# A change to a kernel

A Trainium2 kernel in raw Bass. Each change is traced through the code before it is run; then its result is given, and at the end why.

## The inputs

From the reference program:

~~~python
kernel_name = 'mk_xattn_ffn_d2_seqx_r8_a6c5c4'
~~~

The reference program's inputs, by name, type and shape:

~~~text
x: float32 [4, 256, 256]
ctx_2048: float32 [4, 256, 256]
itok_BxS_0_1023: int32 [4, 256]
mask_BxSxS2_ff0: float32 [4, 256, 256]
L0_xattn_wq: float32 [256, 256]
L0_xattn_bq: float32 [256]
L0_xattn_wk: float32 [256, 256]
L0_xattn_bk: float32 [256]
L0_xattn_wv: float32 [256, 256]
L0_xattn_bv: float32 [256]
L0_xattn_wo: float32 [256, 256]
L0_xattn_bo: float32 [256]
L0_ffn_Wg: float32 [8, 256, 256]
L0_ffn_Wu: float32 [8, 256, 256]
L0_ffn_Wd: float32 [8, 256, 256]
L0_ffn_Wr: float32 [256, 8]
L0_ffn_temperature: float32 [1]
L1_xattn_W_kvc: float32 [256, 64]
L1_xattn_W_dq: float32 [256, 96]
L1_xattn_W_uq: float32 [96, 2048]
L1_xattn_W_qr: float32 [96, 1024]
L1_xattn_W_uk: float32 [64, 2048]
L1_xattn_W_kr: float32 [64, 64]
L1_xattn_W_uv: float32 [64, 2048]
L1_xattn_W_o: float32 [2048, 256]
L1_ffn_ln1_w: float32 [256]
L1_ffn_ln2_w: float32 [256]
L1_ffn_Wq: float32 [256, 4096]
L1_ffn_Wk: float32 [256, 512]
L1_ffn_Wv: float32 [256, 512]
L1_ffn_Wo: float32 [4096, 256]
L1_ffn_Wr: float32 [256, 32]
L1_ffn_expert_bias: float32 [32]
L1_ffn_Wg: float32 [32, 256, 128]
L1_ffn_Wu: float32 [32, 256, 128]
L1_ffn_Wd: float32 [32, 128, 256]
L1_ffn_Wsg: float32 [256, 128]
L1_ffn_Wsu: float32 [256, 128]
L1_ffn_Wsd: float32 [128, 256]
~~~

## The kernel

This version passes the check below. Parts that the changes do not touch are left out, as marked.

~~~python
import math
from contextlib import ExitStack
import concourse.bass as bass
from concourse import mybir
F32 = mybir.dt.float32
F32R = mybir.dt.float32r
BF16 = mybir.dt.bfloat16
I32 = mybir.dt.int32
ALU = mybir.AluOpType
ACT = mybir.ActivationFunctionType
AX_X = mybir.AxisListType.X
P = 128
B, S, D = 4, 256, 256
TOK = B * S
NT = TOK // P
KD = D // P
MAGIC = 1.5 * 2.0 ** 23
NEG = -1e30
class Env:
    def __init__(self, nc, ctx, dram):
        self.nc, self.ctx, self.dram = nc, ctx, dram
        self.stage_ctx, self.stage_sems = ctx, []
    def sb(self, name, shape, dt=F32, ctx=None):
        return (ctx or self.ctx).enter_context(self.nc.sbuf_tensor(name, shape, dt))
    def sem(self, name):
        handle = self.stage_ctx.enter_context(self.nc.semaphore(name))
        self.stage_sems.append(handle)
        return handle
    def stage(self, build):
        with ExitStack() as self.stage_ctx:
# ... lines 31 to 33 left out
            runs, first = [], numbers[0]
            for a, b in zip(numbers, numbers[1:] + [None]):
                if b != a + 1:
                    runs.append(range(first, a + 1))
                    first = b
            with self.nc.Block() as block:
                @block.sync
                def _(sp):
                    for run in runs:
                        sp.sem_clear(run)
def tokens(t):
    return slice(t * P, (t + 1) * P)
def wait_from_one(eng, sem, value):
    if not isinstance(value, int) or value > 0:
        eng.wait_ge(sem, value)
def split3(pe, out, a, b, start, stop):
    (ah, al), (bh, bl) = a, b
# ... lines 51 to 56 stand in the diff
        sb = lambda n, s, d=F32: env.sb(f"{tag}_{n}", s, d, mem)
        self.stats = sb("bn_stats", [P, NT, 6])
        self.moments = sb("moments", [P, NT, 2])
        self.square = sb("square", [P, D]) if rms_weight is not None else None
        self.var_eps = sb("var_eps", [P, NT])
        self.rstd = sb("rstd", [P, NT])
        self.xn = sb("xn", [P, NT, D]) if dst is None else dst
        s = lambda n: env.sem(f"{tag}_{n}")
        self.s_stats, self.s_moments, self.s_var = s("stats_done"), s("moments_done"), s("var_done")
        self.s_rstd, self.s_xn = s("rstd_done"), s("xn_ready")
        self.s_tr, self.s_hi, self.s_lo = s("xT_in_psum"), s("xT_hi_ready"), s("xT_lo_ready")
    def scalar_stats(self, act):
        for t in range(NT):
            if t:
                act.wait_ge(self.s_stats, t)
            act.activation(self.square[:], self.e.x[:, t, :], ACT.Square,
                           accum_out=self.moments[:, t, 0:1]).then_inc(self.s_stats, 1)
    def vector_normalise(self, dve, kept=None):
        x = self.e.x
        if self.rms is None:
# ... lines 77 to 82 left out
            dve.tensor_scalar(self.var_eps[:], self.moments[:, :, 1], 1e-5, None, ALU.add).then_inc(self.s_var, 1)
        else:
            dve.wait_ge(self.s_stats, NT)
            dve.tensor_scalar(self.var_eps[:], self.moments[:, :, 0], 1.0 / D, 1e-5,
                              ALU.mult, ALU.add).then_inc(self.s_var, 1)
# ... lines 88 to 90 left out
        for t in range(NT):
            if self.rms is None:
                dve.tensor_scalar(self.xn[:, t, :], x[:, t, :], self.moments[:, t, 0:1], self.rstd[:, t:t + 1],
                                  ALU.subtract, ALU.mult).then_inc(self.s_xn, 1)
# ... lines 95 to 100 left out
    def tensor_transpose(self, pe, banks):
        for b in range(B):
# ... lines 103 to 106 left out
            for k in range(KD):
                for t in range(2):
                    last = pe.transpose(bank[:, k, t, :], self.xn[:, 2 * b + t, k * P:(k + 1) * P], self.e.ident[:])
            last.then_inc(self.s_tr, 1)
    def scalar_hi(self, act, banks, hi):
        for b in range(B):
            act.wait_ge(self.s_tr, b + 1)
            act.activation(hi[:, :, b * S:(b + 1) * S], banks[b % 2][:].rearrange("p (k q) -> p k q", k=KD),
                           ACT.Copy).then_inc(self.s_hi, 1)
    def vector_lo(self, dve, banks, hi, lo):
        for b in range(B):
            dve.wait_ge(self.s_hi, b + 1)
            cols = slice(b * S, (b + 1) * S)
            dve.tensor_tensor(lo[:, :, cols], banks[b % 2][:].rearrange("p (k q) -> p k q", k=KD),
                              hi[:, :, cols].bitcast(F32), ALU.subtract).then_inc(self.s_lo, 1)
# ... lines 122 to 125 left out
class Quant:
    def __init__(self, env, tag, mem, n):
        self.n = n
        self.scale, self.inv = env.sb(f"{tag}_scale", [P, n], F32, mem), env.sb(f"{tag}_inv", [P, n], F32, mem)
        self.work = env.sb(f"{tag}_work", [P, n, D], F32, mem)
        self.whole = env.sb(f"{tag}_whole", [P, n, D], BF16, mem)
        self.stepped, self.ready = env.sem(f"{tag}_stepped"), env.sem(f"{tag}_ready")
    def run(self, dve, rows):
        n = self.n
        dve.tensor_reduce(self.scale[:], rows, AX_X, ALU.max, apply_absolute_value=True).then_inc(self.stepped, 1)
        dve.wait_ge(self.stepped, 1)
        dve.tensor_scalar(self.scale[:], self.scale[:], 1.0 / QMAX, QEPS, ALU.mult, ALU.max).then_inc(self.stepped, 1)
        dve.wait_ge(self.stepped, 2)
        dve.reciprocal(self.inv[:], self.scale[:]).then_inc(self.stepped, 1)
# ... lines 140 to 147 left out
def quantised_attention(env):
    nc, dram, x = env.nc, env.dram, env.x
    bank = env.bank
    with ExitStack() as mem:
        sb = lambda n, s, d=F32: env.sb(f"qa_{n}", s, d, mem)
        sem = lambda n: env.sem(f"qa_{n}")
# ... lines 154 to 167 left out
        with ExitStack() as prep:
            sp_ = lambda n, s, d=F32: env.sb(f"qa_{n}", s, d, prep)
            norm = Norm(env, "qa", prep)
# ... lines 171 to 177 left out
            s_hi, s_lo, s_ones = sem("hi_ready"), sem("lo_ready"), sem("ones_ready")
            s_diag, s_rows, s_rowc = sem("diag_ready"), sem("w_rows_in_psum"), sem("w_rows_copied")
            s_wTp, s_wT, s_xTp, s_xT = sem("wT_in_psum"), sem("wT_ready"), sem("xqT_in_psum"), sem("xqT_ready")
            s_kv, s_kvc, s_q, s_qs, s_qb = (sem(n) for n in (
# ... lines 182 to 262 left out
        with ExitStack() as loop:
# ... lines 264 to 268 left out
            prob = sl("prob", [P, 4, 2, S])
            nmax, rsum, rinv = sl("nmax", [P, 4, 2]), sl("rsum", [P, 4, 2]), sl("rinv", [P, 4, 2])
            pT = sl("pT", [P, 2, HG0, S])
# ... lines 272 to 274 left out
            s_T, s_Ta, s_Tv = sem("qk_T_in_psum"), sem("q_and_low_keys_copied"), sem("high_keys_copied")
            s_s, s_sm, s_max, s_exp, s_inv = (sem(n) for n in (
                "scores_in_psum", "scores_masked", "max_ready", "exp_ready", "row_inverse_ready"))
            s_pT, s_pTa, s_pTv = sem("pT_in_psum"), sem("pT_copied_by_scalar"), sem("pT_copied_by_vector")
            s_o, s_oc, s_oT, s_done = sem("oT_in_psum"), sem("oT_copied"), sem("o_in_psum"), sem("o_ready")
# ... lines 280 to 302 left out
            def _(act):
                act.wait_ge(s_mask, 16)
                act.wait_ge(s_zero, 2)
                with act.Fori(0, B) as b:
                    with act.Fori(0, NG0) as g:
# ... lines 308 to 316 left out
                        for u in range(4):
                            act.wait_ge(s_max, 4 * it + u + 1)
                            for j in range(2):
                                act.activation(prob[:, u, j, :], prob[:, u, j, :], ACT.Exp, bias=nmax[:, u, j:j + 1],
                                               accum_out=rsum[:, u, j:j + 1]).then_inc(s_exp, 1)
# ... lines 322 to 407 left out
        with ExitStack() as fin:
# ... lines 409 to 411 left out
            s_oTp, s_oT2, s_y, s_ys, s_add = (sem(n) for n in (
# ... lines 413 to 447 left out
I = 128
CH = 512
NC = TOK // CH
RW = 33
def experts(env, tag, layer):
# ... lines 453 to 457 left out
    WCOLS = 2 * KD * I + D
    with ExitStack() as mem:
        sb = lambda n, s, d=F32: env.sb(f"{tag}_{n}", s, d, mem)
        sem = lambda n: env.sem(f"{tag}_{n}")
        rms_w = sb("rms_w", [P, D]) if layer else None
        norm = Norm(env, tag, mem, rms_w)
        h_hi, h_lo = sb("h_hi", [P, KD, TOK], F32R), sb("h_lo", [P, KD, TOK], F32R)
# ... lines 465 to 475 left out
        w_hi = [sb(f"w_hi{j}", [P, WCOLS], F32R) for j in range(2)]
        w_lo = [sb(f"w_lo{j}", [P, WCOLS], F32R) for j in range(2)]
# ... lines 478 to 490 left out
        s_const, s_wr, s_stage = sem("const_loaded"), sem("wr_split"), [sem(f"stage_loaded{j}") for j in range(2)]
# ... lines 492 to 495 left out
        s_hi, s_lo = sem("unit_hi_ready"), sem("unit_lo_ready")
# ... lines 497 to 500 left out
        s_add, s_twice = sem("residual_added"), sem("input_added_again")
        Y = env.bank[0:4]
# ... lines 503 to 655 left out
            def step(ins):
                steps[0] += 1
                ins.then_inc(s_wpart, 1)
                dve.wait_ge(s_wpart, steps[0])
# ... lines 660 to 776 left out
HG = 4
NG = H1 // HG
FW = KVC + RD
def latent_attention(env):
    nc, dram, x = env.nc, env.dram, env.x
    with ExitStack() as mem:
        sb = lambda n, s, d=F32: env.sb(f"la_{n}", s, d, mem)
        sem = lambda n: env.sem(f"la_{n}")
        bank = env.bank
# ... lines 786 to 791 left out
        bias = sb("bias", [P, NT, S], BF16)
# ... lines 793 to 797 left out
        s_val, s_qcp, s_qch, s_qcl = (sem(n) for n in ("vals_ready", "q_cT_in_psum", "q_cT_hi_ready", "q_cT_lo_ready"))
# ... lines 799 to 803 left out
        s_q, s_qc, s_rot, s_roped = sem("q_in_psum"), sem("q_copied"), sem("q_rotated"), sem("q_roped")
        s_qT, s_qTh, s_qTl = sem("qT_in_psum"), sem("qT_hi_ready"), sem("qT_lo_ready")
        s_s, s_max, s_exp, s_inv, s_prob = (sem(n) for n in (
            "scores_in_psum", "max_ready", "exp_ready", "row_inverse_ready", "prob_ready"))
        s_pT, s_pTh, s_pTl = sem("pT_in_psum"), sem("pT_hi_ready"), sem("pT_lo_ready")
        s_o, s_oh, s_ol = sem("oT_in_psum"), sem("oT_hi_ready"), sem("oT_lo_ready")
        s_y, s_add = sem("y_in_psum"), sem("residual_added")
        half = RD // 2
        SCALE = 1.0 / math.sqrt(HD1 + RD)
        with ExitStack() as prep:
            sb = lambda n, s, d=F32: env.sb(f"la_{n}", s, d, prep)
            norm = Norm(env, "la", prep)
# ... lines 816 to 824 left out
            h_hi, h_lo = sb("h_hi", [P, KD, TOK], F32R), sb("h_lo", [P, KD, TOK], F32R)
# ... lines 826 to 879 left out
            def _(dve):
# ... lines 881 to 901 left out
                for t in range(2):
                    cs = lambda v, lo, n: v[:, t, lo:lo + n].unsqueeze(1).broadcast_to([P, B, n])
# ... lines 904 to 924 left out
                for n in range(2):
                    dve.wait_ge(s_kTh, n + 1)
                    cols = slice(n * 512, (n + 1) * 512)
                    dve.tensor_tensor(kT_lo[:, cols], bank[4 + n][:], kT_hi[:, cols].bitcast(F32),
                                      ALU.subtract).then_inc(s_kTl, 1)
                for c in range(2):
                    dve.wait_ge(s_qch, c + 1)
                    cols = slice(c * 512, (c + 1) * 512)
# ... lines 933 to 937 left out
            def _(pe):
# ... lines 939 to 974 left out
                for c in range(2):
                    pe.wait_ge(norm.s_lo, 2 * c + 2)
                    cols = slice(c * 512, (c + 1) * 512)
# ... lines 978 to 986 left out
        sb = lambda n, s, d=F32: env.sb(f"la_{n}", s, d, mem)
# ... lines 988 to 990 left out
        rot_a, rot_b = sb("rot_a", [P, 2, HG, RD]), sb("rot_b", [P, 2, HG, RD])
        qT_hi, qT_lo = sb("qT_hi", [P, 2, HG, P], F32R), sb("qT_lo", [P, 2, HG, P], F32R)
        prob = sb("prob", [P, 4, 2, S])
        nmax, rsum, rinv = sb("nmax", [P, 4, 2]), sb("rsum", [P, 4, 2]), sb("rinv", [P, 4, 2])
        pT_hi, pT_lo = sb("pT_hi", [P, 2, HG, S], F32R), sb("pT_lo", [P, 2, HG, S], F32R)
        oT_hi, oT_lo = sb("oT_hi", [P, HG, S], F32R), sb("oT_lo", [P, HG, S], F32R)
# ... lines 997 to 1021 left out
        def _(act):
            with act.Fori(0, B * NG) as it:
# ... lines 1024 to 1030 left out
                for u in range(4):
                    act.wait_ge(s_max, 4 * it + u + 1)
                    for j in range(2):
                        act.activation(prob[:, u, j, :], bank[4 + u][:, j * S:(j + 1) * S], ACT.Exp,
                                       bias=nmax[:, u, j:j + 1], accum_out=rsum[:, u, j:j + 1]).then_inc(s_exp, 1)
# ... lines 1036 to 1044 left out
        def _(dve):
            with dve.Fori(0, B) as b:
                with dve.Fori(0, NG) as g:
                    it = b * NG + g
                    for t in range(2):
                        dve.wait_ge(s_qc, 2 * it + t + 1)
                        cs = lambda v, lo, n: v[:, t, lo:lo + n].unsqueeze(1).broadcast_to([P, HG, n])
# ... lines 1052 to 1054 left out
                        dve.tensor_tensor(rot_b[:, t, :, half:], q[:, t, :, KVC:KVC + half], cs(key_sin, half, half),
                                          ALU.mult).then_inc(s_rot, 1)
                    for t in range(2):
                        dve.wait_ge(s_qTh, 2 * it + t + 1)
                        dve.tensor_tensor(qT_lo[:, t], bank[2 + t][:].rearrange("p (h n) -> p h n", h=HG),
                                          qT_hi[:, t].bitcast(F32), ALU.subtract).then_inc(s_qTl, 1)
                    def inverse(u):
                        dve.wait_ge(s_exp, 8 * it + 2 * u + 2)
                        dve.reciprocal(rinv[:, u, :], rsum[:, u, :]).then_inc(s_inv, 1)
                    def pT_low(u):
                        dve.wait_ge(s_pTh, 4 * it + u + 1)
                        dve.tensor_tensor(pT_view(pT_lo, u), bank[2 + u % 2][:].rearrange("p (k j n) -> p k j n", k=2, j=2),
                                          pT_view(pT_hi, u).bitcast(F32), ALU.subtract).then_inc(s_pTl, 1)
                    for u in range(4):
                        dve.wait_ge(s_s, 4 * it + u + 1)
                        dve.tensor_reduce(nmax[:, u, :], bank[4 + u][:].rearrange("p (j n) -> p j n", j=2), AX_X,
                                          ALU.max, negate=True).then_inc(s_max, 1)
# ... lines 1072 to 1076 left out
                    for j in range(2):
                        dve.wait_ge(s_oh, 2 * it + j + 1)
                        dve.tensor_tensor(oT_lo[:, 2 * j:2 * j + 2, :], bank[j][:].rearrange("p (h n) -> p h n", h=2),
                                          oT_hi[:, 2 * j:2 * j + 2, :].bitcast(F32), ALU.subtract).then_inc(s_ol, 1)
                    dve.wait_ge(s_y, it + 1)
                    rows2 = x[:, bass.ds(2 * b, 2), :]
                    dve.tensor_tensor(rows2, bank[4][:].rearrange("p (t d) -> p t d", t=2), rows2,
                                      ALU.add).then_inc(s_add, 1)
            dve.wait_ge(s_add, B * NG + 1)
        @block.tensor
        def _(pe):
            with pe.Fori(0, B) as b:
                with pe.Fori(0, NG) as g:
                    it = b * NG + g
                    pe.wait_ge(s_slot, 3 * b + 3)
                    cols = bass.ts(b, S)
                    pe.wait_ge(s_ol, 2 * it + 1)
                    for t in range(2):
                        last = split3(pe, bank[t][:], (qs_hi[:, tokens(t)], qs_lo[:, tokens(t)]),
                                      (wa_hi[:].rearrange("p h f -> p (h f)")[:, bass.ts(g, 512)],
                                       wa_lo[:].rearrange("p h f -> p (h f)")[:, bass.ts(g, 512)]), True, True)
                        last.then_inc(s_q, 1)
                    for t in range(2):
                        pe.wait_ge(s_roped, 2 * it + t + 1)
                        for h in range(HG):
                            last = pe.transpose(bank[2 + t][:, h * P:(h + 1) * P], q[:, t, h, :], env.ident[:])
                        last.then_inc(s_qT, 1)
                    pe.wait_ge(s_add, it + 1)
                    for u in range(4):
                        t, p = u // 2, u % 2
                        pe.wait_ge(s_qTl, 2 * it + t + 1)
                        for j in range(2):
                            h = 2 * p + j
                            out = bank[4 + u][:, j * S:(j + 1) * S]
                            split3(pe, out, (qT_hi[:, t, h, :], qT_lo[:, t, h, :]), (kT_hi[:, cols], kT_lo[:, cols]),
                                   True, False)
                            last = pe.matmul(out, env.ident_bf[:], bias[:].rearrange("p t n -> p (t n)")[:, bass.ds(b * 2 * S + t * S, S)],
                                             start=False, stop=True, skip_group_check=True)
                        last.then_inc(s_s, 1)
                    for u in range(4):
                        pe.wait_ge(s_prob, 4 * it + u + 1)
# ... lines 1118 to 1120 left out
                        for k in range(2):
                            for j in range(2):
                                last = pe.transpose(view[:, k, j, :], prob[:, u, j, k * P:(k + 1) * P], env.ident[:])
                        last.then_inc(s_pT, 1)
                    for p in range(2):
                        pe.wait_ge(s_pTl, 4 * it + 3 + p)
                        for k in range(2):
                            for part in (pT_hi, pT_lo):
                                last = pe.matmul(bank[p][:], vs[:, k, :],
                                                 part[:, k, 2 * p:2 * p + 2, :].rearrange("p h n -> p (h n)"),
                                                 start=k == 0 and part is pT_hi, stop=k == 1 and part is pT_lo)
                        last.then_inc(s_o, 1)
                    for t in range(2):
                        for h in range(HG):
                            if t == 0 and h % 2 == 0:
                                pe.wait_ge(s_ol, 2 * it + h // 2 + 2)
                            head = bass.ds(g * HG * D + h * D, D)
                            last = split3(pe, bank[4][:, t * D:(t + 1) * D], (oT_hi[:, h, tokens(t)], oT_lo[:, h, tokens(t)]),
                                          (c_hi[:].rearrange("p h d -> p (h d)")[:, head],
                                           c_lo[:].rearrange("p h d -> p (h d)")[:, head]), h == 0, h == HG - 1)
                    last.then_inc(s_y, 1)
# ... lines 1142 to 1147 stand in the diff
    half = HD // 2
    bank = env.bank
# ... lines 1150 to 1161 stand in the diff
                sp.dma_start(rms_w[:], dram["ln1_rows"]).then_inc(s_w, 16)
            @block.gpsimd
            def _(pool):
                pool.tensor_copy(env.x_in[:], x[:]).then_inc(s_keep, 1)
                layer_norm.gpsimd_rstd(pool)
                norm.gpsimd_rstd(pool)
            @block.scalar
            def _(act):
# ... lines 1170 to 1175 stand in the diff
                dve.wait_ge(s_w, 16)
# ... lines 1177 to 1182 stand in the diff
        cos, sin = sb("cos", [P, 2, HD]), sb("sin", [P, 2, HD])
        causal = sb("causal", [P, P], BF16)
        stage_w, stage_wo = sb("stage_w", [P, KD, QKV]), sb("stage_wo", [P, REP, D])
        w_hi, w_lo = sb("w_hi", [P, KD, QKV], F32R), sb("w_lo", [P, KD, QKV], F32R)
# ... lines 1187 to 1193 stand in the diff
        nmax, rsum, rinv = sb("nmax", [P, REP, 2]), sb("rsum", [P, REP, 2]), sb("rinv", [P, REP, 2])
        pT = sb("pT", [P, REP, S + P])
# ... lines 1196 to 1224 stand in the diff
                sp.dma_start(dst[:], dram[name]).then_inc(s_const, 16)
# ... lines 1226 to 1401 stand in the diff
        env.x = env.sb("x", [P, NT, D])
        env.x_in = env.sb("x_in", [P, NT, D])
        env.ident, env.ident_bf = env.sb("ident", [P, P]), env.sb("ident_bf", [P, P], BF16)
        env.minus_half = env.sb("minus_half", [P, NT])
        env.bank = [ctx.enter_context(nc.psum_tensor(f"bank{i}", [P, 512], F32)) for i in range(8)]
        s_in, s_out, s_half = env.sem("inputs_loaded"), env.sem("out_stored"), env.sem("minus_half_ready")
        with nc.Block() as block:
            @block.sync
            def _(sp):
                sp.dma_start(env.x[:], dram["x"]).then_inc(s_in, 16)
                sp.dma_start(env.ident[:], dram["ident"]).then_inc(s_in, 16)
                sp.dma_start(env.ident_bf[:], dram["ident_bf"]).then_inc(s_in, 16)
                sp.wait_ge(s_in, 48)
            @block.gpsimd
            def _(pool):
                pool.memset(env.minus_half[:], -0.5).then_inc(s_half, 1)
# ... lines 1418 to 1420 left out
        if "B" in stages:
# ... lines 1422 to 1424 left out
        if "D" in stages:
# ... lines 1426 to 1428 left out
        with nc.Block() as block:
            @block.sync
            def _(sp):
                sp.dma_start(out, env.x[:]).then_inc(s_out, 16)
                sp.wait_ge(s_out, 16)
def rows(v, n=128):
    import numpy as np
    return np.broadcast_to(v, (n,) + v.shape)
def layout(i):
# ... lines 1438 to 1444 left out
    d["ident"] = np.eye(P, dtype=np.float32)
    d["ident_bf"] = np.eye(P).astype(bf)
# ... lines 1447 to 1449 left out
    d["f0_weights"] = c(np.stack([unit_weights(g[e][:, f], u[e][:, f], w[e][f]) for e in range(8)
                                  for f in (slice(0, 128), slice(128, 256))]))
# ... lines 1452 to 1492 left out
def rotary(width):
    import numpy as np
    half = width // 2
# ... lines 1496 to 1499 left out
    cos, sin = np.cos(ang.astype(np.float64)), np.sin(ang.astype(np.float64))
    return lay(cos, cos), lay(-sin, sin)
def kernel(**inputs):
# ... lines 1503 to 1507 left out
    dram = {k[3:]: nc.dram_tensor(k, v.shape, mybir.dt.from_np(v.dtype), kind="ExternalInput").ap()
# ... lines 1509 to 1514 left out
~~~

## The check

Each version is built for the chip and then run in the instruction-level simulator with its race detector on. The run must end, and the outputs must be finite and agree with the reference within bounds. A version can fail by a data race, a semaphore race, a deadlock, NaN or inf, wrong values, a read of memory that it has not written, or a refusal by the build. The simulator fills memory that was never written with NaN and refuses most reads of bytes that still belong to an earlier tile.

## Change 1, to the kernel above

~~~diff
--- before.py
+++ after.py
@@ -51,6 +51,19 @@
     pe.matmul(out, ah, bh, start=start, stop=False, skip_group_check=True)
     pe.matmul(out, ah, bl, start=False, stop=False, skip_group_check=True)
     return pe.matmul(out, al, bh, start=False, stop=stop, skip_group_check=True)
+class Group:
+    def __init__(self, n, outer, inner):
+        self.n, self.outer, self.inner = n, outer, inner
+def pipelined(eng, outer, inner, begin, step, finish):
+    begin(Group(0, 0, 0))
+    with eng.Fori(0, outer - 1) as o:
+        with eng.Fori(0, inner - 1) as i:
+            step(Group(o * inner + i, o, i), Group(o * inner + i + 1, o, i + 1), False)
+        step(Group(o * inner + inner - 1, o, inner - 1), Group(o * inner + inner, o + 1, 0), True)
+    last = outer - 1
+    with eng.Fori(0, inner - 1) as i:
+        step(Group(last * inner + i, last, i), Group(last * inner + i + 1, last, i + 1), False)
+    finish(Group(outer * inner - 1, last, inner - 1))
 class Norm:
     def __init__(self, env, tag, mem, rms_weight=None, dst=None):
         self.e, self.tag, self.rms = env, tag, rms_weight
@@ -1142,6 +1155,7 @@
 NKV, REP, HD = 4, 8, 128
 QKV = (REP + 2) * HD
 NR = REP + 1
+TURNS = [(), (0, 1), (2, 3), (4, 5), (6,), (7,)]
 def grouped_attention(env):
     nc, dram, x = env.nc, env.dram, env.x
     SCALE = 1.0 / math.sqrt(HD)
@@ -1150,12 +1164,12 @@
     with ExitStack() as mem:
         sb = lambda n, s, d=F32: env.sb(f"ga_{n}", s, d, mem)
         sem = lambda n: env.sem(f"ga_{n}")
-        h_hi, h_lo = sb("h_hi", [P, KD, TOK], F32R), sb("h_lo", [P, KD, TOK], F32R)
+        h_hi, h_lo = sb("h_hi", [P, KD, TOK + S], F32R), sb("h_lo", [P, KD, TOK + S], F32R)
         with ExitStack() as prep:
             rms_w = env.sb("ga_rms_w", [P, D], F32, prep)
             layer_norm = Norm(env, "ga_ln", prep, dst=x)
             norm = Norm(env, "ga", prep, rms_w)
-            s_w, s_keep = sem("norm_weight_loaded"), sem("input_kept")
+            s_w, s_keep, s_again = sem("norm_weight_loaded"), sem("input_kept"), sem("first_batch_again")
             block = prep.enter_context(nc.Block())
             @block.sync
             def _(sp):
@@ -1170,6 +1184,8 @@
                 act.wait_ge(layer_norm.s_xn, NT)
                 norm.scalar_stats(act)
                 norm.scalar_hi(act, bank[0:2], h_hi)
+                act.activation(h_hi[:, :, TOK:], h_hi[:, :, 0:S].bitcast(F32), ACT.Copy).then_inc(s_again, 1)
+                act.wait_ge(s_again, 1)
             @block.vector
             def _(dve):
                 layer_norm.vector_normalise(dve, s_keep)
@@ -1177,6 +1193,8 @@
                 norm.vector_normalise(dve)
                 norm.vector_lo(dve, bank[0:2], h_hi, h_lo)
                 dve.wait_ge(norm.s_lo, B)
+                dve.tensor_copy(h_lo[:, :, TOK:], h_lo[:, :, 0:S]).then_inc(s_again, 1)
+                dve.wait_ge(s_again, 1)
             @block.tensor
             def _(pe):
                 norm.tensor_transpose(pe, bank[0:2])
@@ -1187,7 +1205,8 @@
         wo_hi, wo_lo = sb("wo_hi", [P, REP, D], F32R), sb("wo_lo", [P, REP, D], F32R)
         hs_hi, hs_lo = sb("hs_hi", [P, KD, S], F32R), sb("hs_lo", [P, KD, S], F32R)
         qkv = sb("qkv", [P, 2, QKV])
-        rot_a, rot_b = sb("rot_a", [P, NR, HD]), sb("rot_b", [P, NR, HD])
+        val = sb("val", [P, 2, HD])
+        rot = sb("rot", [P, NR, HD])
         roped = sb("roped", [P, 2, NR, HD])
         T_hi, T_lo = sb("T_hi", [P, NR, S], F32R), sb("T_lo", [P, NR, S], F32R)
         prob = sb("prob", [P, REP, P + S])
@@ -1196,29 +1215,21 @@
         oT_hi, oT_lo = sb("oT_hi", [P, REP, S], F32R), sb("oT_lo", [P, REP, S], F32R)
         s_const, s_stage, s_stwo = sem("constants_loaded"), sem("w_loaded"), sem("wo_loaded")
         s_whi, s_wlo = sem("w_hi_ready"), sem("w_lo_ready")
+        s_wohi, s_wolo = sem("wo_hi_ready"), sem("wo_lo_ready")
         s_hs = sem("batch_slot_ready")
         s_q, s_qc, s_rot, s_rope = sem("qkv_in_psum"), sem("qkv_copied"), sem("qkv_rotated"), sem("qkv_roped")
+        s_val = sem("values_ready")
         s_T, s_Th, s_Tl = sem("T_in_psum"), sem("T_hi_ready"), sem("T_lo_ready")
         s_s, s_max, s_exp, s_inv, s_prob = (sem(n) for n in (
             "scores_in_psum", "max_ready", "exp_ready", "row_inverse_ready", "prob_ready"))
         s_pT, s_pTc = sem("pT_in_psum"), sem("pT_copied")
         s_o, s_oh, s_ol = sem("oT_in_psum"), sem("oT_hi_ready"), sem("oT_lo_ready")
         s_y, s_add = sem("y_in_psum"), sem("residual_added")
-        CHUNKS = [(0, 512), (512, 512), (1024, 256)]
+        CHUNKS = [(1024, 256), (0, 512), (512, 512)]
         NCH = len(CHUNKS)
+        TILE_COLS = ((0, slice(0, P)), (1, slice(P, P + S)))
+        Y = bank[7]
         block = mem.enter_context(nc.Block())
-        def pT_copy(act, it, h):
-            act.wait_ge(s_pT, REP * it + h + 1)
-            act.activation(pT[:, h, :], bank[2 + h % 2][:, 0:S + P], ACT.Copy).then_inc(s_pTc, 1)
-        def turn(pe, it, h):
-            pe.wait_ge(s_prob, 2 * (REP * it + h) + 2)
-            if h == 0:
-                pe.wait_ge(s_Tl, 5 * it + 5)
-            if h >= 2:
-                pe.wait_ge(s_pTc, REP * it + h - 1)
-            for block_at, src in ((0, 0), (P, P), (S, S)):
-                last = pe.transpose(bank[2 + h % 2][:, block_at:block_at + P], prob[:, h, src:src + P], env.ident[:])
-            last.then_inc(s_pT, 1)
         @block.sync
         def _(sp):
             for dst, name in ((cos, "ga_cos"), (sin, "ga_sin"), (causal, "causal")):
@@ -1226,176 +1237,266 @@
             sp.dma_start(stage_w[:], dram["ga_w"][0]).then_inc(s_stage, 16)
             sp.dma_start(stage_wo[:], dram["ga_wo"][0]).then_inc(s_stwo, 16)
             with sp.Fori(0, NKV - 1) as g:
-                sp.wait_ge(s_whi, 2 * g + 1)
-                sp.wait_ge(s_wlo, 2 * g + 1)
+                sp.wait_ge(s_whi, NCH * g + NCH)
+                sp.wait_ge(s_wlo, NCH * g + NCH)
                 sp.dma_start(stage_w[:], dram["ga_w"][g + 1]).then_inc(s_stage, 16)
-                sp.wait_ge(s_whi, 2 * g + 2)
-                sp.wait_ge(s_wlo, 2 * g + 2)
+                sp.wait_ge(s_wohi, g + 1)
+                sp.wait_ge(s_wolo, g + 1)
                 sp.dma_start(stage_wo[:], dram["ga_wo"][g + 1]).then_inc(s_stwo, 16)
         @block.gpsimd
         def _(pool):
-            with pool.Fori(0, NKV) as g:
-                pool.wait_ge(s_whi, 2 * g + 1)
-                pool.tensor_tensor(w_lo[:], stage_w[:], w_hi[:].bitcast(F32), ALU.subtract).then_inc(s_wlo, 1)
-                pool.wait_ge(s_whi, 2 * g + 2)
-                pool.tensor_tensor(wo_lo[:], stage_wo[:], wo_hi[:].bitcast(F32), ALU.subtract).then_inc(s_wlo, 1)
-                with pool.Fori(0, B) as b:
-                    it = g * B + b
-                    for t in range(2):
-                        pool.wait_ge(s_rot, 6 * it + 3 * t + 3)
-                        pool.tensor_tensor(roped[:, t], rot_a[:], rot_b[:], ALU.add).then_inc(s_rope, 1)
-                    for h in range(REP):
-                        pool.wait_ge(s_inv, REP * it + h + 1)
-                        for t, cols in ((0, slice(0, P)), (1, slice(P, P + S))):
-                            n = cols.stop - cols.start
-                            pool.tensor_tensor(prob[:, h, cols], prob[:, h, cols],
-                                               rinv[:, h, t:t + 1].broadcast_to([P, n]),
-                                               ALU.mult).then_inc(s_prob, 1)
+            def wo_low(g):
+                pool.wait_ge(s_wohi, g + 1)
+                pool.tensor_tensor(wo_lo[:], stage_wo[:], wo_hi[:].bitcast(F32), ALU.subtract).then_inc(s_wolo, 1)
+            def normalise(n):
+                for h in range(REP):
+                    pool.wait_ge(s_inv, REP * n + h + 1)
+                    for t, cols in TILE_COLS:
+                        pool.tensor_tensor(prob[:, h, cols], prob[:, h, cols],
+                                           rinv[:, h, t:t + 1].broadcast_to([P, cols.stop - cols.start]),
+                                           ALU.mult).then_inc(s_prob, 1)
+            def keep_values(n):
+                pool.wait_ge(s_qc, 2 * NCH * n + 2 * NCH)
+                wait_from_one(pool, s_o, 4 * n)
+                pool.tensor_copy(val[:], qkv[:, :, NR * HD:]).then_inc(s_val, 1)
+            def step(cur, nxt, edge):
+                keep_values(nxt.n)
+                normalise(nxt.n)
+                if edge:
+                    wo_low(nxt.outer)
+            keep_values(0)
+            wo_low(0)
+            normalise(0)
+            pipelined(pool, NKV, B, lambda first: None, step, lambda last: None)
         @block.scalar
         def _(act):
-            with act.Fori(0, NKV) as g:
-                act.wait_ge(s_add, B * g + 1)
+            def w_high(g):
                 act.wait_ge(s_stage, 16 * g + 16)
-                act.activation(w_hi[:], stage_w[:], ACT.Copy).then_inc(s_whi, 1)
+                wait_from_one(act, s_q, 2 * NCH * B * g)
+                for lo, w in CHUNKS:
+                    act.activation(w_hi[:, :, lo:lo + w], stage_w[:, :, lo:lo + w], ACT.Copy).then_inc(s_whi, 1)
+            def wo_high(g):
                 act.wait_ge(s_stwo, 16 * g + 16)
-                act.activation(wo_hi[:], stage_wo[:], ACT.Copy).then_inc(s_whi, 1)
-                with act.Fori(0, B) as b:
-                    it = g * B + b
-                    for t in range(2):
-                        for n, (lo, w) in enumerate(CHUNKS):
-                            act.wait_ge(s_q, 2 * NCH * it + NCH * t + n + 1)
-                            act.activation(qkv[:, t, lo:lo + w], bank[(NCH * t + n) % 2][:, 0:w],
-                                           ACT.Copy).then_inc(s_qc, 1)
-                    act.wait_ge(s_T, 5 * it + 1)
-                    act.activation(T_hi[:, REP, :], bank[2][:, 0:S], ACT.Copy).then_inc(s_Th, 1)
-                    for n in range(4):
-                        act.wait_ge(s_T, 5 * it + n + 2)
-                        act.activation(T_hi[:, 2 * n:2 * n + 2, :], bank[3 - n % 2][:].rearrange("p (h n) -> p h n", h=2),
-                                       ACT.Copy, scale=SCALE).then_inc(s_Th, 1)
-                    for h in range(REP):
-                        act.wait_ge(s_max, 2 * (REP * it + h) + 2)
-                        for t, cols in ((0, slice(0, P)), (1, slice(P, P + S))):
-                            act.activation(prob[:, h, cols], bank[4 + h % 4][:, t * S:t * S + (t + 1) * P], ACT.Exp,
-                                           bias=nmax[:, h, t:t + 1], accum_out=rsum[:, h, t:t + 1]).then_inc(s_exp, 1)
-                        if h >= 3:
-                            pT_copy(act, it, h - 3)
-                    for h in range(REP - 3, REP):
-                        pT_copy(act, it, h)
-                    for p in range(4):
-                        act.wait_ge(s_o, 4 * it + p + 1)
-                        act.activation(oT_hi[:, 2 * p:2 * p + 2, :], bank[p % 2][:].rearrange("p (h n) -> p h n", h=2),
-                                       ACT.Copy).then_inc(s_oh, 1)
+                wait_from_one(act, s_y, B * g)
+                act.activation(wo_hi[:], stage_wo[:], ACT.Copy).then_inc(s_wohi, 1)
+            def project(n, m):
+                t, (lo, w) = m // NCH, CHUNKS[m % NCH]
+                act.wait_ge(s_q, 2 * NCH * n + m + 1)
+                if m == 0:
+                    wait_from_one(act, s_val, n)
+                act.activation(qkv[:, t, lo:lo + w], bank[m % 2][:, 0:w], ACT.Copy).then_inc(s_qc, 1)
+            def pT_copy(n, h):
+                act.wait_ge(s_pT, REP * n + h + 1)
+                act.activation(pT[:, h, :], bank[2 + h % 2][:, 0:S + P], ACT.Copy).then_inc(s_pTc, 1)
+            def outputs(n):
+                for p in range(4):
+                    act.wait_ge(s_o, 4 * n + p + 1)
+                    act.activation(oT_hi[:, 2 * p:2 * p + 2, :], bank[p % 2][:].rearrange("p (h n) -> p h n", h=2),
+                                   ACT.Copy).then_inc(s_oh, 1)
+            def turned(n):
+                act.wait_ge(s_T, 5 * n + 1)
+                act.activation(T_hi[:, REP, :], bank[2][:, 0:S], ACT.Copy).then_inc(s_Th, 1)
+                for i in range(4):
+                    act.wait_ge(s_T, 5 * n + i + 2)
+                    act.activation(T_hi[:, 2 * i:2 * i + 2, :], bank[3 - i % 2][:].rearrange("p (h n) -> p h n", h=2),
+                                   ACT.Copy, scale=SCALE).then_inc(s_Th, 1)
+            def exps(n):
+                for h in range(REP):
+                    act.wait_ge(s_max, 2 * (REP * n + h) + 2)
+                    for t, cols in TILE_COLS:
+                        act.activation(prob[:, h, cols], bank[4 + h % 4][:, t * S:t * S + (t + 1) * P], ACT.Exp,
+                                       bias=nmax[:, h, t:t + 1], accum_out=rsum[:, h, t:t + 1]).then_inc(s_exp, 1)
+            def begin(first):
+                w_high(0)
+                for m in range(2 * NCH):
+                    project(0, m)
+                wo_high(0)
+                turned(0)
+                exps(0)
+            def step(cur, nxt, edge):
+                if edge:
+                    w_high(nxt.outer)
+                for m in range(2 * NCH):
+                    project(nxt.n, m)
+                    for h in TURNS[m]:
+                        pT_copy(cur.n, h)
+                outputs(cur.n)
+                turned(nxt.n)
+                exps(nxt.n)
+                if edge:
+                    wo_high(nxt.outer)
+            def finish(last):
+                for h in range(REP):
+                    pT_copy(last.n, h)
+                outputs(last.n)
+            pipelined(act, NKV, B, begin, step, finish)
         @block.vector
         def _(dve):
-            dve.memset(nmax[:, 0, :], 0.0).then_inc(s_ol, 1)
-            dve.memset(nmax[:, 1, :], 0.0).then_inc(s_add, 1)
-            dve.wait_ge(s_const, 48)
-            with dve.Fori(0, NKV) as g:
-                with dve.Fori(0, B) as b:
-                    it = g * B + b
-                    dve.wait_ge(s_add, it + 1)
-                    dve.tensor_copy(hs_hi[:], h_hi[:, :, bass.ts(b, S)]).then_inc(s_hs, 1)
-                    dve.tensor_copy(hs_lo[:], h_lo[:, :, bass.ts(b, S)]).then_inc(s_hs, 1)
+            def w_low(g):
+                for n, (lo, w) in enumerate(CHUNKS):
+                    dve.wait_ge(s_whi, NCH * g + n + 1)
+                    dve.tensor_tensor(w_lo[:, :, lo:lo + w], stage_w[:, :, lo:lo + w], w_hi[:, :, lo:lo + w].bitcast(F32),
+                                      ALU.subtract).then_inc(s_wlo, 1)
+            def batch_slot(n, b):
+                wait_from_one(dve, s_q, 2 * NCH * n)
+                dve.tensor_copy(hs_hi[:], h_hi[:, :, bass.ds(b * S, S)]).then_inc(s_hs, 1)
+                dve.tensor_copy(hs_lo[:], h_lo[:, :, bass.ds(b * S, S)]).then_inc(s_hs, 1)
+            def rope(n):
+                for t in range(2):
+                    dve.wait_ge(s_qc, 2 * NCH * n + NCH * t + NCH)
+                    q3 = qkv[:, t, 0:NR * HD].rearrange("p (h f) -> p h f", h=NR)
+                    cs = lambda v, lo, w: v[:, t, lo:lo + w].unsqueeze(1).broadcast_to([P, NR, w])
+                    dve.tensor_tensor(roped[:, t], q3, cs(cos, 0, HD), ALU.mult).then_inc(s_rot, 1)
+                    dve.tensor_tensor(rot[:, :, 0:half], q3[:, :, half:], cs(sin, 0, half), ALU.mult).then_inc(s_rot, 1)
+                    dve.tensor_tensor(rot[:, :, half:], q3[:, :, 0:half], cs(sin, half, half), ALU.mult).then_inc(s_rot, 1)
+                    dve.wait_ge(s_rot, 6 * n + 3 * t + 3)
+                    dve.tensor_tensor(roped[:, t], roped[:, t], rot[:], ALU.add).then_inc(s_rope, 1)
+            def outputs_low(n):
+                for p in range(4):
+                    dve.wait_ge(s_oh, 4 * n + p + 1)
+                    dve.tensor_tensor(oT_lo[:, 2 * p:2 * p + 2, :], bank[p % 2][:].rearrange("p (h n) -> p h n", h=2),
+                                      oT_hi[:, 2 * p:2 * p + 2, :].bitcast(F32), ALU.subtract).then_inc(s_ol, 1)
+            def turned_low(n):
+                dve.wait_ge(s_Th, 5 * n + 1)
+                dve.tensor_tensor(T_lo[:, REP, :], bank[2][:, 0:S], T_hi[:, REP, :].bitcast(F32),
+                                  ALU.subtract).then_inc(s_Tl, 1)
+                for i in range(4):
+                    dve.wait_ge(s_Th, 5 * n + i + 2)
+                    dve.scalar_tensor_tensor(T_lo[:, 2 * i:2 * i + 2, :],
+                                             bank[3 - i % 2][:].rearrange("p (h n) -> p h n", h=2), SCALE,
+                                             T_hi[:, 2 * i:2 * i + 2, :].bitcast(F32),
+                                             ALU.mult, ALU.subtract).then_inc(s_Tl, 1)
+            def maxima(n):
+                def inverse(h):
+                    dve.wait_ge(s_exp, 2 * (REP * n + h) + 2)
+                    dve.reciprocal(rinv[:, h, :], rsum[:, h, :]).then_inc(s_inv, 1)
+                for h in range(REP):
+                    dve.wait_ge(s_s, REP * n + h + 1)
                     for t in range(2):
-                        dve.wait_ge(s_qc, 2 * NCH * it + NCH * t + NCH)
-                        if t:
-                            dve.wait_ge(s_rope, 2 * it + 1)
-                        q3 = qkv[:, t, 0:NR * HD].rearrange("p (h f) -> p h f", h=NR)
-                        cs = lambda v, lo, n: v[:, t, lo:lo + n].unsqueeze(1).broadcast_to([P, NR, n])
-                        dve.tensor_tensor(rot_a[:], q3, cs(cos, 0, HD), ALU.mult).then_inc(s_rot, 1)
-                        dve.tensor_tensor(rot_b[:, :, 0:half], q3[:, :, half:], cs(sin, 0, half), ALU.mult).then_inc(s_rot, 1)
-                        dve.tensor_tensor(rot_b[:, :, half:], q3[:, :, 0:half], cs(sin, half, half), ALU.mult).then_inc(s_rot, 1)
-                    dve.wait_ge(s_Th, 5 * it + 1)
-                    dve.tensor_tensor(T_lo[:, REP, :], bank[2][:, 0:S], T_hi[:, REP, :].bitcast(F32),
-                                      ALU.subtract).then_inc(s_Tl, 1)
-                    for n in range(4):
-                        dve.wait_ge(s_Th, 5 * it + n + 2)
-                        dve.scalar_tensor_tensor(T_lo[:, 2 * n:2 * n + 2, :],
-                                                 bank[3 - n % 2][:].rearrange("p (h n) -> p h n", h=2), SCALE,
-                                                 T_hi[:, 2 * n:2 * n + 2, :].bitcast(F32),
-                                                 ALU.mult, ALU.subtract).then_inc(s_Tl, 1)
-                    def inverse(h):
-                        dve.wait_ge(s_exp, 2 * (REP * it + h) + 2)
-                        dve.reciprocal(rinv[:, h, :], rsum[:, h, :]).then_inc(s_inv, 1)
-                    for h in range(REP):
-                        dve.wait_ge(s_s, REP * it + h + 1)
-                        for t in range(2):
-                            dve.tensor_reduce(nmax[:, h, t:t + 1], bank[4 + h % 4][:, t * S:t * S + (t + 1) * P], AX_X,
-                                              ALU.max, negate=True).then_inc(s_max, 1)
-                        if h >= 1:
-                            inverse(h - 1)
-                    inverse(REP - 1)
-                    for p in range(4):
-                        dve.wait_ge(s_oh, 4 * it + p + 1)
-                        dve.tensor_tensor(oT_lo[:, 2 * p:2 * p + 2, :], bank[p % 2][:].rearrange("p (h n) -> p h n", h=2),
-                                          oT_hi[:, 2 * p:2 * p + 2, :].bitcast(F32), ALU.subtract).then_inc(s_ol, 1)
-                    dve.wait_ge(s_y, it + 1)
-                    rows2 = x[:, bass.ds(2 * b, 2), :]
-                    dve.tensor_tensor(rows2, bank[4][:].rearrange("p (t d) -> p t d", t=2), rows2,
-                                      ALU.add).then_inc(s_add, 1)
-            dve.wait_ge(s_add, B * NKV + 1)
+                        dve.tensor_reduce(nmax[:, h, t:t + 1], bank[4 + h % 4][:, t * S:t * S + (t + 1) * P], AX_X,
+                                          ALU.max, negate=True).then_inc(s_max, 1)
+                    if h >= 2:
+                        inverse(h - 2)
+                inverse(REP - 2)
+                inverse(REP - 1)
+            def residual(n, b):
+                dve.wait_ge(s_y, n + 1)
+                rows2 = x[:, bass.ds(2 * b, 2), :]
+                dve.tensor_tensor(rows2, Y[:].rearrange("p (t d) -> p t d", t=2), rows2, ALU.add).then_inc(s_add, 1)
+            def begin(first):
+                dve.wait_ge(s_const, 48)
+                batch_slot(0, 0)
+                w_low(0)
+                rope(0)
+                batch_slot(1, 1)
+                turned_low(0)
+                maxima(0)
+            def step(cur, nxt, edge):
+                if edge:
+                    w_low(nxt.outer)
+                rope(nxt.n)
+                batch_slot(nxt.n + 1, nxt.inner + 1)
+                outputs_low(cur.n)
+                turned_low(nxt.n)
+                residual(cur.n, cur.inner)
+                maxima(nxt.n)
+            def finish(last):
+                outputs_low(last.n)
+                residual(last.n, last.inner)
+            pipelined(dve, NKV, B, begin, step, finish)
+            dve.wait_ge(s_add, B * NKV)
         @block.tensor
         def _(pe):
-            pe.wait_ge(s_const, 48)
-            with pe.Fori(0, NKV) as g:
-                with pe.Fori(0, B) as b:
-                    it = g * B + b
-                    pe.wait_ge(s_wlo, 2 * g + 2)
-                    pe.wait_ge(s_hs, 2 * it + 2)
-                    pe.wait_ge(s_ol, 4 * it + 1)
+            def project(nxt, m):
+                n = nxt.n
+                t, (lo, w) = m // NCH, CHUNKS[m % NCH]
+                if m == 0:
+                    pe.wait_ge(s_hs, 2 * n + 2)
+                    wait_from_one(pe, s_ol, 4 * n)
+                if m < NCH:
+                    pe.wait_ge(s_wlo, NCH * nxt.outer + m + 1)
+                if m >= 2:
+                    pe.wait_ge(s_qc, 2 * NCH * n + m - 1)
+                for k in range(KD):
+                    last = split3(pe, bank[m % 2][:, 0:w], (hs_hi[:, k, tokens(t)], hs_lo[:, k, tokens(t)]),
+                                  (w_hi[:, k, lo:lo + w], w_lo[:, k, lo:lo + w]), k == 0, k == KD - 1)
+                last.then_inc(s_q, 1)
+            def turn_probs(n, h):
+                pe.wait_ge(s_prob, 2 * (REP * n + h) + 2)
+                if h >= 2:
+                    pe.wait_ge(s_pTc, REP * n + h - 1)
+                for to, src in ((0, 0), (P, P), (S, S)):
+                    last = pe.transpose(bank[2 + h % 2][:, to:to + P], prob[:, h, src:src + P], env.ident[:])
+                last.then_inc(s_pT, 1)
+            def attend(n):
+                pe.wait_ge(s_val, n + 1)
+                for p in range(4):
+                    pe.wait_ge(s_pTc, REP * n + 2 * p + 2)
+                    if p >= 2:
+                        pe.wait_ge(s_ol, 4 * n + p - 1)
+                    o3 = bank[p % 2][:].rearrange("p (h n) -> p h n", h=2)
+                    pe.matmul(bank[p % 2][:], val[:, 0, :], pT[:, 2 * p:2 * p + 2, 0:S],
+                              start=True, stop=False, skip_group_check=True)
+                    pe.matmul(o3[:, :, P:], val[:, 1, :], pT[:, 2 * p:2 * p + 2, S:],
+                              start=False, stop=True, skip_group_check=True).then_inc(s_o, 1)
+            def turn_heads(n):
+                for t in range(2):
+                    pe.wait_ge(s_rope, 2 * n + t + 1)
+                    last = pe.transpose(bank[2][:, t * P:(t + 1) * P], roped[:, t, REP, :], env.ident[:])
+                last.then_inc(s_T, 1)
+                for i in range(4):
+                    if i >= 1:
+                        pe.wait_ge(s_Tl, 5 * n + i)
+                    for j in range(2):
+                        for t in range(2):
+                            last = pe.transpose(bank[3 - i % 2][:, j * S + t * P:j * S + (t + 1) * P],
+                                                roped[:, t, 2 * i + j, :], env.ident[:])
+                    last.then_inc(s_T, 1)
+            def output(n):
+                for t in range(2):
+                    for h in range(REP):
+                        if t == 0 and h % 2 == 0:
+                            pe.wait_ge(s_ol, 4 * n + h // 2 + 1)
+                        last = split3(pe, Y[:, t * D:(t + 1) * D], (oT_hi[:, h, tokens(t)], oT_lo[:, h, tokens(t)]),
+                                      (wo_hi[:, h, :], wo_lo[:, h, :]), h == 0, h == REP - 1)
+                last.then_inc(s_y, 1)
+            def scores(n):
+                for h in range(REP):
+                    if h == 3:
+                        wait_from_one(pe, s_add, n)
+                    if h >= 4:
+                        pe.wait_ge(s_exp, 2 * (REP * n + h - 4) + 2)
+                    pe.wait_ge(s_Tl, 5 * n + 2 + h // 2)
                     for t in range(2):
-                        for n, (lo, w) in enumerate(CHUNKS):
-                            m = NCH * t + n
-                            if m >= 2:
-                                pe.wait_ge(s_qc, 2 * NCH * it + m - 1)
-                            for k in range(KD):
-                                last = split3(pe, bank[m % 2][:, 0:w], (hs_hi[:, k, tokens(t)], hs_lo[:, k, tokens(t)]),
-                                              (w_hi[:, k, lo:lo + w], w_lo[:, k, lo:lo + w]), k == 0, k == KD - 1)
-                            last.then_inc(s_q, 1)
-                    pe.wait_ge(s_rope, 2 * it + 2)
-                    for t in range(2):
-                        last = pe.transpose(bank[2][:, t * P:(t + 1) * P], roped[:, t, REP, :], env.ident[:])
-                    last.then_inc(s_T, 1)
-                    for n in range(4):
-                        if n >= 1:
-                            pe.wait_ge(s_Tl, 5 * it + n)
-                        for j in range(2):
-                            for t in range(2):
-                                last = pe.transpose(bank[3 - n % 2][:, j * S + t * P:j * S + (t + 1) * P],
-                                                    roped[:, t, 2 * n + j, :], env.ident[:])
-                        last.then_inc(s_T, 1)
-                    pe.wait_ge(s_add, it + 1)
-                    for h in range(REP):
-                        if h >= 4:
-                            pe.wait_ge(s_exp, 2 * (REP * it + h - 4) + 2)
-                        pe.wait_ge(s_Tl, 5 * it + 2 + h // 2)
-                        for t in range(2):
-                            out = bank[4 + h % 4][:, t * S:(t + 1) * S]
-                            split3(pe, out, (T_hi[:, h, tokens(t)], T_lo[:, h, tokens(t)]),
-                                   (T_hi[:, REP, :], T_lo[:, REP, :]), True, False)
-                            last = pe.matmul(out[:, t * P:(t + 1) * P], env.ident_bf[:], causal[:], start=False, stop=True,
-                                             skip_group_check=True)
-                        last.then_inc(s_s, 1)
-                        if h >= 3:
-                            turn(pe, it, h - 3)
-                    for h in range(REP - 3, REP):
-                        turn(pe, it, h)
-                    for p in range(4):
-                        pe.wait_ge(s_pTc, REP * it + 2 * p + 2)
-                        if p >= 2:
-                            pe.wait_ge(s_ol, 4 * it + p)
-                        o3 = bank[p % 2][:].rearrange("p (h n) -> p h n", h=2)
-                        pe.matmul(bank[p % 2][:], qkv[:, 0, NR * HD:], pT[:, 2 * p:2 * p + 2, 0:S],
-                                  start=True, stop=False, skip_group_check=True)
-                        pe.matmul(o3[:, :, P:], qkv[:, 1, NR * HD:], pT[:, 2 * p:2 * p + 2, S:],
-                                  start=False, stop=True, skip_group_check=True).then_inc(s_o, 1)
-                    for t in range(2):
-                        for h in range(REP):
-                            if t == 0 and h % 2 == 0:
-                                pe.wait_ge(s_ol, 4 * it + h // 2 + 2)
-                            last = split3(pe, bank[4][:, t * D:(t + 1) * D], (oT_hi[:, h, tokens(t)], oT_lo[:, h, tokens(t)]),
-                                          (wo_hi[:, h, :], wo_lo[:, h, :]), h == 0, h == REP - 1)
-                    last.then_inc(s_y, 1)
+                        out = bank[4 + h % 4][:, t * S:(t + 1) * S]
+                        split3(pe, out, (T_hi[:, h, tokens(t)], T_lo[:, h, tokens(t)]),
+                               (T_hi[:, REP, :], T_lo[:, REP, :]), True, False)
+                        last = pe.matmul(out[:, t * P:(t + 1) * P], env.ident_bf[:], causal[:], start=False, stop=True,
+                                         skip_group_check=True)
+                    last.then_inc(s_s, 1)
+            def begin(first):
+                pe.wait_ge(s_const, 48)
+                for m in range(2 * NCH):
+                    project(first, m)
+                turn_heads(0)
+                scores(0)
+            def step(cur, nxt, edge):
+                for m in range(2 * NCH):
+                    project(nxt, m)
+                    for h in TURNS[m]:
+                        turn_probs(cur.n, h)
+                attend(cur.n)
+                turn_heads(nxt.n)
+                pe.wait_ge(s_wolo, cur.outer + 1)
+                output(cur.n)
+                scores(nxt.n)
+            def finish(last):
+                for h in range(REP):
+                    turn_probs(last.n, h)
+                attend(last.n)
+                pe.wait_ge(s_wolo, NKV)
+                output(last.n)
+            pipelined(pe, NKV, B, begin, step, finish)
 def program(nc, dram, out, stages=("A", "B", "C", "D", "E")):
     with ExitStack() as ctx:
         env = Env(nc, ctx, dram)
~~~

### Trace

1. The diff, hunk by hunk.
 - Adds `Group` and `pipelined`: begin, 15 steps, finish.
 - Adds `TURNS`, which interleaves six projections with eight head turns.
 - `h_hi`, `h_lo` grow to `TOK + S` columns. New semaphore `s_again`, incremented and waited by scalar and vector.
 - `rot_a`, `rot_b` become `rot`; `val` is new.
 - New semaphores `s_wohi`, `s_wolo`, `s_val`; `CHUNKS` is reordered; `Y = bank[7]`.
 - Sync waits change for `stage_w`, `stage_wo`.
 - Gpsimd loses the rope add and the `w_lo` subtraction and gains `keep_values`.
 - Scalar, vector and tensor streams become pipelined over banks 0-7. The vector memsets that seeded `s_ol` and `s_add` go.

2. Trip counts. B = 4 and NKV = 4. `begin` handles group 0. The inner loop gives (0→1), (1→2), (2→3), then the edge step gives (3→4). The outer loop runs three times, and the tail gives (12→13), (13→14), (14→15). `finish` handles 15. That is 15 steps for 16 groups, the same on all four pipelined engines.

3. The extra columns. `batch_slot(nxt.n + 1, nxt.inner + 1)` has `nxt.inner` up to 3, so it reads batch 4, columns 1024 to 1279, which fit. An edge step has `nxt.inner` 0 and reads batch 1. At the last step it asks for group 16 and waits `s_q` at 96; 16 groups of 6 projections give 96. The tail is written as a copy of batch 0, the right rows for the first batch of the next group.

4. Who orders the tail's source? Vector has `dve.wait_ge(norm.s_lo, B)` before its copy, so `h_lo` is complete. Scalar reads columns 0:S of `h_hi`, its own earlier output, with no direct wait on `s_hi`. Its wait on `s_tr` at 3 or more would cover this if the transpose waits for bank 0 to be released through `s_lo`. That wait is in left-out lines, so this link is not established on the page.

5. Can the wrong increment meet `s_again`? Scalar and vector each do `.then_inc(s_again, 1)` and then `wait_ge(s_again, 1)`. No printed edge runs from either copy to the other. Scalar's increment alone can release vector's wait before vector's copy completes, and the reverse. The semaphore is thus ambiguous at 1; a value of 2 would identify both. This is a genuine candidate for a semaphore race. Whether the data suffer depends on how the enclosing block ends, which these lines do not show.

6. Space in the main scope. `h_hi` and `h_lo` add 2 × 2 × 256 × 4 = 4096 bytes and `val` adds 1024, while dropping one rotary buffer saves 9 × 128 × 4 = 4608. Net growth is 512 bytes. The visible tensors of this scope plus the permanent ones come to about 184,000 bytes, against the roughly 208 KiB the Trainium skill gives as usable. Space closes.

7. Weights. `w_high(g)` waits `s_stage` at 16g + 16 and `s_q` at 24g, so projections of the previous weight group have finished before `w_hi` is overwritten. `w_low` waits each `s_whi` chunk. Sync refills `stage_w` only at 3g + 3 on both `s_whi` and `s_wlo`. `wo_high(g)` waits `s_y` at 4g, and `wo_low` follows `s_wohi`. These close.

8. Values and rope. For group 1, `keep_values` waits `s_qc` at 12 and `s_o` at 4, so `val` is not replaced before `attend(0)` has read it. Scalar's `project(1, 0)` waits `s_val` at 1 before replacing `qkv`. Vector waits `s_rot` at 6n + 3t + 3 before adding `rot` to `roped`, covering the read after write on one engine. Gpsimd's new copy touches SBUF only, as it must, since the Trainium skill's PSUM page bars GpSimd from PSUM. These close.

9. Can `begin` finish? Vector issues `batch_slot(0, 0)` with no wait, bringing `s_hs` to 2, and then waits `s_whi`. Scalar produces three chunks and vector gives `s_wlo` 1 to 3. In `project(first, m)`, n is the integer 0, so `wait_from_one(pe, s_ol, 0)` emits nothing. Six projections raise `s_q` to 6, scalar raises `s_qc` to 6, rope raises `s_rope` to 2, and `turn_heads(0)` and `scores(0)` follow. Scores of heads 4 to 7 wait `s_exp`, which scalar supplies in `exps(0)`. `begin` closes.

10. The first step on the tensor queue: cur.n = 0, nxt.n = 1. It starts with `project(nxt, 0)`, whose first waits are `s_hs` at 4 and `wait_from_one(pe, s_ol, 4 * n)`. In the loop n is a register expression, so the wait is emitted, with value 4 × 1 = 4. `batch_slot(1, 1)` supplies `s_hs` 4. Who supplies `s_ol` 4?

11. The sole increment of `s_ol` left is in `outputs_low`. The removed line `dve.memset(nmax[:, 0, :], 0.0).then_inc(s_ol, 1)` used to seed one, so `s_ol` stands at 0. The four increments of `outputs_low(0)` follow `dve.wait_ge(s_oh, 4 * n + p + 1)`. `s_oh` rises in scalar `outputs(0)`, after `act.wait_ge(s_o, 1)`. `s_o` rises only in `attend`. On the tensor queue `attend(cur.n)` for group 0 is issued after the whole loop `for m in range(2 * NCH): project(nxt, m)`. The queue is parked on the loop's first trip.

12. Can anything break the cycle? Scalar's step sits at `project(1, 0)`, waiting `s_q` at 7, which the parked projection would give. Vector's `rope(1)` waits `s_qc` at 9 and sits ahead of `outputs_low(0)`. Gpsimd's `keep_values(1)` waits `s_qc` at 12. No other engine increments `s_ol`. Banks 0 and 1 would need only the outputs of group nxt.n - 2 to be released, a count of 4(n - 1), which is 0 here. The wait is one group too high for the new order, a form that suited the old unpipelined loop. The cycle is the same on every schedule.

13. Remaining places. `scores(1)` at head 3 waits `s_add` at 1; vector issues `residual(0)` before `maxima(1)`, and `output(0)` precedes `scores(1)`, so bank 7 is freed without a cycle. In `attend`, p = 2 waits `s_ol` at 4n + 1 and p = 3 at 4n + 2, the releases of banks 0 and 1. In `output(n)` heads 0 and 1 need 4n + 1, which fits `outputs_low`. These close.

14. Weighing. Two faults stand: the ambiguous `s_again` in the preparation block, which depends on how the detector judges two engines incrementing towards a wait at 1, and the wait of step 10, which no increment can reach. The first comes earlier in time but is not shown to disturb data. The second is certain on every schedule: in the first pipelined step the tensor queue waits for `s_ol` 4, which only its own later `attend(0)` can lead to. The forecast is a hang, with a semaphore race as the rival.

Verdict before the run: it deadlocks (chance of passing: 2 in 100).

### Result

The version failed with a semaphore race.

~~~text
SemaphoreRace: DVE (I-2501) increments semaphore 147:ga_first_batch_again from 1 to 2 and is not ordered after Activation (I-2529)'s wait for it >= 1, which can be met by Activation (I-2440) (incremented it to 1) and also by this update: on hardware the wait may pass after either.
~~~

## Trying a fix

Step 5 found it: Activation (I-2440) meets I-2529's wait for `ga_first_batch_again` at 1, and DVE (I-2501) raises it to 2 unordered. Both waits must count both copies. The patch also mends step 11's `s_ol` deadlock and `attend` overwriting banks 0 and 1 before `project`'s copies.

~~~diff
--- before.py
+++ after.py
@@ -1186,5 +1186,5 @@
                 norm.scalar_hi(act, bank[0:2], h_hi)
                 act.activation(h_hi[:, :, TOK:], h_hi[:, :, 0:S].bitcast(F32), ACT.Copy).then_inc(s_again, 1)
-                act.wait_ge(s_again, 1)
+                act.wait_ge(s_again, 2)
             @block.vector
             def _(dve):
@@ -1195,5 +1195,5 @@
                 dve.wait_ge(norm.s_lo, B)
                 dve.tensor_copy(h_lo[:, :, TOK:], h_lo[:, :, 0:S]).then_inc(s_again, 1)
-                dve.wait_ge(s_again, 1)
+                dve.wait_ge(s_again, 2)
             @block.tensor
             def _(pe):
@@ -1413,5 +1413,4 @@
                 if m == 0:
                     pe.wait_ge(s_hs, 2 * n + 2)
-                    wait_from_one(pe, s_ol, 4 * n)
                 if m < NCH:
                     pe.wait_ge(s_wlo, NCH * nxt.outer + m + 1)
@@ -1486,4 +1485,5 @@
                     for h in TURNS[m]:
                         turn_probs(cur.n, h)
+                pe.wait_ge(s_qc, 2 * NCH * nxt.n + 2 * NCH)
                 attend(cur.n)
                 turn_heads(nxt.n)
~~~

At 2 neither increment can be missed, and neither copy waits for the other. Dropping the `s_ol` wait is safe: `output(n - 2)` already waited for 4(n - 1), and `s_hs` follows `rope(0)` for group 1. Before `attend`, `s_qc` at 6(n + 1), with n here `nxt.n`, proves projections 4 and 5 copied; scalar reaches that count without `attend`. The left-out edge behind the `h_hi` tail and the block's end remain the risks, so passing is likely, not certain. Chance of passing: 80 in 100.

The patched version failed with a data race.

~~~text
RaceCondition: Single-core race (core 0)
WRITE(ga_rot) without proper synchronization with prior op READ(ga_rot) which is DVE instruction #1099, but this WRITE is only synchronized with DVE instructions through #1098.
Prior Instruction I-3466 : DVE TensorTensor wait:S[ga_qkv_rotated]>=3 out=[dt.float32@ga_roped_set:[[2304, 128], [1, 1152]]] in=[dt.float32@ga_roped_set:[[2304, 128], [1, 1152]], dt.float32@ga_rot_set:[[1152, 128], [1, 1152]]] op=AluOpType.add  update:S[ga_qkv_roped]++1
Current Instruction I-3469 : DVE TensorTensor out=[dt.float32@ga_rot_set:[[1152, 128], [128, 9], [1, 64]]] in=[dt.float32@ga_qkv_set+1344:[[2560, 128], [128, 9], [1, 64]], dt.float32@ga_sin_set+128:[[256, 128], [0, 9], [1, 64]]] op=AluOpType.mult  update:S[ga_qkv_rotated]++1
~~~

### A second try, on top of the first

The `s_again` race is gone, and a fault that it hid now shows, in code the first patch left alone. In `rope`, I-3466 (DVE #1099) adds `rot` into `roped[:, t]` and raises `s_rope`. I-3469 is a later write of `rot`: its inputs start at `qkv` offset 1344 = 1280 + 64 and `sin` offset 128, so it is the first-half multiply of t = 1. The `s_qc` wait between them concerns scalar's copies, and nothing waits for the add; DVE is proven complete only through #1098. Change 1 moved the add from gpsimd to vector and dropped the old `if t:` wait on `s_rope`. Waiting at t = 1 for 2n + 1 restores it. At t = 0 of a later group the previous add is already covered through `turn_heads`, `s_T`, `s_Th` and `turned_low`.

~~~diff
--- before.py
+++ after.py
@@ -1345,4 +1345,6 @@
                 for t in range(2):
                     dve.wait_ge(s_qc, 2 * NCH * n + NCH * t + NCH)
+                    if t:
+                        dve.wait_ge(s_rope, 2 * n + 1)
                     q3 = qkv[:, t, 0:NR * HD].rearrange("p (h f) -> p h f", h=NR)
                     cs = lambda v, lo, w: v[:, t, lo:lo + w].unsqueeze(1).broadcast_to([P, NR, w])
~~~

The t = 0 add is issued ahead of the wait and raises `s_rope` to 2n + 1, so the wait cannot hang, and all writes of `rot` for t = 1 follow it. The other printed buffers reused on one engine (`val`, `pT`, `T_lo`, `oT_lo`, `rinv`, `hs_hi`) are covered through other engines' waits. The run stopped before showing the pipelined steps clean, so the `s_ol` and `s_qc` repairs are still untested; that is the main risk. Chance of passing: 80 in 100.

The patched version passed the check.

The pass confirms the four repairs together; only the `s_rope` wait was tested alone, and nothing was run on a chip. The patch cures both reported faults. At 2, each preparation stream also waits for the other's copy. "Both waits must count both copies" is too strong: two semaphores, with each stream waiting for its own, would do. "Nothing waits for the add" is false: `pe.wait_ge(s_rope, 2 * n + t + 1)` does, but it does not hold vector's next write.

## Why change 1 failed

An increment that a wait did not count is safe when it is ordered after the wait or after the increments that the wait counted. Neither order existed between the two copies that raise `s_again`. Before the change there was no such semaphore, so nothing protected it.

The second fault has another rule: a vector write over bytes that an earlier vector instruction reads, as here, needs that read to be known complete in this check. In the old code `if t: dve.wait_ge(s_rope, 2 * it + 1)` held vector back until gpsimd's add had read `rot_a` and `rot_b`. With the add on vector, `rot` still needs that wait. The run shows this need for the check; no run showed a chip letting the write overtake the read.

The first message says that hardware too may pass the wait after either update. Whether data would suffer is unclear: the tail is first read much later, by `batch_slot(4, 4)`, and the effect of the block's end is not printed.

The trace in hindsight. Step 5 found the first fault, and step 14 ranked it second because it was "not shown to disturb data". The check fails on an ambiguous wait whether or not data changes, and the preparation block precedes the pipeline, so this was met first.

Step 8 closed `rope` too early: it checked the read after write on `rot` at t = 0 and 1, but not the write at t = 1 over bytes that the add of t = 0 reads. The removed `if t:` wait was in the diff.

Step 9 says that vector issues `batch_slot(0, 0)` with no wait, but `dve.wait_ge(s_const, 48)` stands before it. The three constant loads meet that wait, so the step's conclusion holds.

The deadlock of steps 10 to 12 stands by the printed code, though no run reached it with the wait in place. The patched version has removed `wait_from_one(pe, s_ol, 4 * n)`.

Step 13 closed `attend` by checking only p = 2 and p = 3. Projection m = 4 uses bank 0. Before `attend` writes that bank at p = 0, the tensor queue has waited on `s_qc` only through m = 3, and on `s_pTc` only through head 5, which scalar copies after m = 3. Scalar's read of m = 4 is therefore unordered with that write, a likely race that no run showed. The patched version adds `pe.wait_ge(s_qc, 2 * NCH * nxt.n + 2 * NCH)`.

To carry over. When instructions that are not ordered with each other raise one semaphore, check that each increment that a wait does not count is ordered after that wait or after the increments that it counts. If not, and the uncounted increment can meet the wait in place of a counted one, count the semaphore race as a failure in its own right, and place it by when it is met. When a change moves an operation to another engine, check its reads against the next write of the same buffer, even where both now sit on one engine.
